# A change to a kernel

A Trainium2 kernel in raw Bass. Each change is traced through the code before it is run; then its result is given, and at the end why.

## The inputs

From the reference program:

~~~python
kernel_name = 'mk_xattn_seq_d1_seqx_r4_e59146'
_drawn_inputs = setup_inputs
def setup_inputs(seed: int=0):
    np.random.seed(seed)
    _w = jnp.asarray
    def _rec_inputs():
        import jax
        import jax.numpy as jnp
        _rk = jax.random.key(seed)
        x = -0.0002928 + 1 * jax.random.normal(jax.random.fold_in(_rk, 1), (8, 512, 256), jnp.float32)
        _lenS = 512 - jax.random.randint(jax.random.fold_in(_rk, 7), (8,), 0, max(1, 512 // 4) + 1, jnp.int32)
        _lenS2 = 1601 - jax.random.randint(jax.random.fold_in(_rk, 8), (8,), 0, max(1, 1601 // 4) + 1, jnp.int32)
        _ctx_1024P = jax.random.normal(jax.random.fold_in(_rk, 11), (8, 16, 256), jnp.float32)
        _ctx_1024c = jax.random.dirichlet(jax.random.fold_in(_rk, 511), 0.3 * jnp.ones((16,), jnp.float32), (8, 1601))
        _ctx_1024t = jnp.einsum('bsk,bkd->bsd', _ctx_1024c, _ctx_1024P)
        _ctx_1024t = _ctx_1024t * jax.lax.rsqrt(jnp.mean(jnp.square(_ctx_1024t)) + 1e-12) * 0.953939
        ctx_1024 = 4.13588e-05 + 0.999923 * (_ctx_1024t + 0.3 * jax.random.normal(jax.random.fold_in(_rk, 611), (8, 1601, 256), jnp.float32))
        return (x, ctx_1024)
    x, ctx_1024 = _rec_inputs()
    def _L0_xattn_setup():
        import jax, jax.numpy as jnp
        import numpy as np
        N_HEAD = 16
        Q_DIM = 256
        V_DIM = 256
        LN_EPS = 1e-05
        key = jax.random.key(seed)
        ks = jax.random.split(key, 13)
        b, lq, lv = (4, 256, 512)
        s_q = 1.0 / np.sqrt(Q_DIM)
        s_v = 1.0 / np.sqrt(V_DIM)
        return {'q': jax.random.normal(ks[0], (b, lq, Q_DIM), jnp.float32), 'k': jax.random.normal(ks[1], (b, lv, Q_DIM), jnp.float32), 'v': jax.random.normal(ks[2], (b, lv, V_DIM), jnp.float32), 'Wq': jax.random.normal(ks[3], (Q_DIM, Q_DIM), jnp.float32) * s_q, 'bq': jnp.zeros((Q_DIM,), jnp.float32), 'Wk': jax.random.normal(ks[4], (Q_DIM, Q_DIM), jnp.float32) * s_q, 'bk': jnp.zeros((Q_DIM,), jnp.float32), 'Wv': jax.random.normal(ks[5], (V_DIM, V_DIM), jnp.float32) * s_v, 'bv': jnp.zeros((V_DIM,), jnp.float32), 'Wo': jax.random.normal(ks[6], (V_DIM, V_DIM), jnp.float32) * s_v, 'bo': jnp.zeros((V_DIM,), jnp.float32), 'ln_g': jnp.ones((V_DIM,), jnp.float32), 'ln_b': jnp.zeros((V_DIM,), jnp.float32)}
    _L0_xattn_all = _L0_xattn_setup()
    _L0_xattn_in = {k: v for k, v in _L0_xattn_all.items() if k in ('Wq', 'bq', 'Wk', 'bk', 'Wv', 'bv', 'Wo', 'bo', 'ln_g', 'ln_b')}
    del _L0_xattn_all
    return {'x': x, 'ctx_1024': ctx_1024, 'L0_xattn_Wq': _L0_xattn_in['Wq'], 'L0_xattn_bq': _L0_xattn_in['bq'], 'L0_xattn_Wk': _L0_xattn_in['Wk'], 'L0_xattn_bk': _L0_xattn_in['bk'], 'L0_xattn_Wv': _L0_xattn_in['Wv'], 'L0_xattn_bv': _L0_xattn_in['bv'], 'L0_xattn_Wo': _L0_xattn_in['Wo'], 'L0_xattn_bo': _L0_xattn_in['bo'], 'L0_xattn_ln_g': _L0_xattn_in['ln_g'], 'L0_xattn_ln_b': _L0_xattn_in['ln_b']}
def setup_inputs(seed=0):
    import zlib
    import numpy as np
    out = dict(_drawn_inputs(seed))
    spreads = {'L0_xattn_bq': (0.0, 0.401),
     'L0_xattn_bk': (0.0, 0.8),
     'L0_xattn_bv': (0.0, 0.1),
     'L0_xattn_bo': (0.0, 0.1),
     'L0_xattn_ln_g': (1.0, 0.2),
     'L0_xattn_ln_b': (0.0, 0.1)}
    factors = {}
    for name, (base, spread) in spreads.items():
        noise = np.random.default_rng([zlib.crc32(name.encode()), seed]).standard_normal(out[name].shape)
        drawn = base * np.exp(spread * noise) if base else spread * noise
        out[name] = jnp.asarray(drawn.astype(out[name].dtype))
    for name, factor in factors.items():
        out[name] = (out[name] * factor).astype(out[name].dtype)
    return out
~~~

## The kernel

This version passes the check below. Parts that the changes do not touch are left out, as marked.

~~~python
from contextlib import ExitStack
import concourse.bass as bass
from concourse import mybir
F32 = mybir.dt.float32
F32R = mybir.dt.float32r
BF16 = mybir.dt.bfloat16
ALU = mybir.AluOpType
ACT = mybir.ActivationFunctionType
AX = mybir.AxisListType
P = 128
BANK = 512
BATCHES, QUERIES, DIM = 8, 512, 256
KEYS = 1601
HEADS, HD = 16, 16
LN_EPS = 1e-5
HALVES = DIM // P
GROUP = 4
GROUPS = HEADS // GROUP
PAIRS = GROUP // 2
QTILES = QUERIES // P
FULL = KEYS // P
REST = KEYS - FULL * P
KTILES = FULL + 1
WIDE = KEYS // BANK
EVEN = REST + REST % 2
KP = 1604
VW = HD + 1
SCALE = 1.0 / HD ** 0.5
assert QUERIES == BANK and KEYS == WIDE * BANK + REST and QTILES * EVEN <= BANK
HI, LO = 0, 1
PROD = 3 * HD
ROWS = PROD + 2
TILE = 64
PRODUCTS = [(HI, HI), (LO, HI), (HI, LO)]
KWIDE = [402, 402, 400, 400]
# ... lines 36 to 41 stand in the diff
UNITS = BATCHES * GROUPS
TILES = UNITS * KTILES
IN_BATCH = GROUPS * KTILES
LEAD = 18
# ... lines 46 to 48 left out
RING = 4
assert TILES % 2 == 0
def period(u):
    items = []
    for p in range(PAIRS):
        items += [("Y", u, p, t, c, i) for t in range(QTILES) for c in range(WIDE) for i in range(2)]
        items += [("R", u, p, 0), ("R", u, p, 1)]
    return items
# ... lines 57 to 64 stand in the diff
           + [(24 + 2 * j, ("pv", j)) for j in range(VPIECES)]
           + [(38 + 2 * j, ("pk", 1, j)) for j in range(KPIECES)])
ENDING = ([(3 + t, ("o", t)) for t in range(QTILES)] + [(8, ("n", 0)), (9, ("n", 1))]
# ... lines 68 to 70 left out
class Plan:
    def __init__(self):
        self.items = []
        maxima = []
# ... lines 75 to 91 stand in the diff
                self.gaps[s, k] = self.extras(s) if what == "extra" else self.take_maxima(what)
        self.ending = self.add([of_batch(it, BATCHES - 1) for _, it in ENDING])
        assert self.taken == len(maxima) and not self.owed
        self.at = {it: n for n, it in enumerate(self.items)}
        self.dve_items = [n for n, it in enumerate(self.items) if it[0] not in BY_ACT]
        order = list(self.dve_items)
# ... lines 98 to 106 left out
        for n, it in enumerate(self.items):
            bank = min(range(RING), key=lambda i: -1 if last[i] is None else last[i])
# ... lines 109 to 112 left out
    def add(self, items):
        n = len(self.items)
        self.items += items
        return range(n, n + len(items))
    def take_maxima(self, count):
        items = []
        for it in self.maxima[self.taken:self.taken + count]:
            items.append(it)
            self.taken += 1
            for u in [u for u in self.owed if self.taken == self.owed[u]]:
                items.append(("m", u))
                del self.owed[u]
            if is_last_maxima(it):
                self.owed[it[1]] = min(self.taken + TURN_AT, len(self.maxima))
                if self.owed[it[1]] == self.taken:
                    items.append(("m", it[1]))
                    del self.owed[it[1]]
        return self.add(items)
    def extras(self, s):
        b, at = divmod(s, IN_BATCH)
        items = []
        if b:
            items += [of_batch(it, b - 1) for tile, it in ENDING if tile in (at, at + 1)]
# ... lines 136 to 142 stand in the diff
    vunits = nc.dram_tensor("vunits", [BATCHES, GROUPS, P, KTILES * GROUP * VW], F32, kind="Internal").ap()
    with ExitStack() as stack:
        def sb(name, shape, dt):
            return stack.enter_context(nc.sbuf_tensor(name, shape, dt))
        def sem(name):
            return stack.enter_context(nc.semaphore(name))
        ident = sb("ident", [P, P], F32)
        zero = sb("zero", [P, 1], F32)
# ... lines 151 to 156 stand in the diff
        x_in = sb("x_in", [P, HALVES, QUERIES], F32)
        ctx_in = sb("ctx_in", [P, HALVES, KP], F32)
        ctxT = [sb(f"ctxT{n}", [P, HALVES, KP], F32R) for n in (HI, LO)]
        xT = [sb(f"xT{n}", [P, HALVES, QUERIES], F32R) for n in (HI, LO)]
        whole = sb("whole", [P, KP], F32)
        high = sb("high", [P, KP], F32R)
        v_stage = sb("v_stage", [P, GROUPS, KTILES, GROUP, VW], F32)
        keys = [sb(f"keys{g}", [P, PAIRS, KP], F32R) for g in range(GROUPS)]
# ... lines 165 to 168 left out
        SHIFTS = 2 * PAIRS * QTILES
        neg = [sb(f"neg{n}", [P, SHIFTS], F32) for n in range(2)]
        negT = [[sb(f"negT{n}{part}", [SHIFTS, P], F32R) for part in (HI, LO)] for n in range(2)]
        def over(tensor, start, *dims):
            n = 1
            for d in dims:
                n *= d
            names = "abc"[:len(dims)]
            return tensor[:, start:start + n].rearrange(
                f"p ({' '.join(names)}) -> p {' '.join(names)}", **dict(zip(names, dims)))
        flat = probs[:, :, :].rearrange("p a b -> p (a b)")
        w_in = over(flat, 0, 3, HALVES, DIM)
        o_out = sb("o_out", [P, GROUPS, QUERIES], F32)
# ... lines 182 to 187 stand in the diff
        ctx_flat = ctx_in[:, :, :].rearrange("p h k -> p (h k)")
        o_norm = over(ctx_flat, 0, QTILES, HEADS, HD)
        o_normT = over(ctx_flat, QTILES * DIM, QTILES, HALVES, P)
        y = sb("y", [P, QTILES, DIM], F32)
        stats = sb("stats", [P, QTILES, 6], F32)
# ... lines 193 to 199 left out
        wv_loaded = sem("wv_loaded")
# ... lines 201 to 207 left out
        bv_spread = sem("bv_spread")
        bv_timed = sem("bv_timed")
        bias_made = sem("bias_made")
        keys_ones = [sem(f"keys_ones{g}") for g in range(GROUPS)]
        weights_hi = sem("weights_hi")
# ... lines 213 to 218 stand in the diff
        ctx_split = sem("ctx_split")
        q_high = sem("q_high")
        q_split = sem("q_split")
        k_high = [sem(f"k_high{m}") for m in range(HALVES)]
        k_split = [sem(f"k_split{m}") for m in range(HALVES)]
        first_q_written = [sem(f"first_q_written{m}") for m in range(HALVES)]
# ... lines 225 to 234 stand in the diff
        kq_loaded = [sem(f"kq_loaded{g}") for g in range(GROUPS)]
        v_loaded = [sem(f"v_loaded{g}") for g in range(GROUPS)]
        item_made = sem("item_made")
        dve_took = sem("dve_took")
        act_took = sem("act_took")
# ... lines 240 to 254 left out
        out_written = sem("out_written")
        last_scaled = sem("last_scaled")
# ... lines 257 to 264 stand in the diff
        def bank_of(n):
            return ring[plan.banks[n]]
        def took(n):
            return (plan.act_number if plan.items[n][0] in BY_ACT else plan.dve_number)[n] + 1
        block = stack.enter_context(nc.Block())
        @block.sync
        def _(sp):
            def load_x(b):
                sp.dma_start(x_in[:, :, :], xT_in[b].rearrange("(h p) q -> p h q", p=P)).then_inc(x_loaded, 16)
            def load_ctx(b):
                sp.dma_start(ctx_in[:, :, :], ctxT_in[b].rearrange("(h p) k -> p h k", p=P)).then_inc(ctx_loaded, 16)
            def store_first_q():
                for m in range(HALVES):
                    cols = slice(m * QUERIES, (m + 1) * QUERIES)
                    for part, src in ((HI, q_high0), (LO, q_whole0)):
                        sp.dma_start(qparts[0, 2 * m:2 * m + 2, :, :, part * HD:(part + 1) * HD, :].rearrange(
                            "g p i r q -> (g p i) r q"), src[:, cols]).then_inc(first_q_written[m], 16)
            def store_first_k():
                for part, src in ((HI, high_f32), (LO, whole[:, :])):
                    sp.dma_start(kparts[0, 0:2, :, :, part * HD:(part + 1) * HD, :].rearrange(
                        "g p i r k -> (g p i) r k"), src).then_inc(first_k_written, 16)
# ... lines 286 to 303 left out
            def place_shift(u):
                b, g = divmod(u, GROUPS)
                sp.wait_ge(dve_took, took(plan.at["m", u]))
                n = PAIRS * QTILES
                for i in range(2):
                    for half in (HI, LO):
                        row = TILE * i + PROD + half
                        sp.dma_start(qrys[g][row:row + 1, :, :].bitcast(F32).rearrange("o p (t j) -> o (p t) j", j=P),
                                     negT[u % 2][half][i * n:(i + 1) * n, :].bitcast(F32)
                                     ).then_inc(shift_placed[g], 16)
# ... lines 314 to 350 stand in the diff
            sp.wait_ge(v_written, 16)
            load_v(0, 0)
            place_shift(0)
            load_v(0, 1)
            sp.wait_ge(first_lo, 3)
            load_ctx(1)
            sp.wait_ge(k_written[1], 16 * KQ_STORES)
            sp.wait_ge(keys_ones[2], 1)
# ... lines 359 to 361 left out
            sp.wait_ge(keys_ones[3], 1)
# ... lines 363 to 365 left out
            for b in range(BATCHES - 1):
# ... lines 367 to 388 left out
                sp.wait_ge(act_took, took(plan.at["pv", n, VPIECES - 1]))
# ... lines 390 to 408 left out
        def _(pool):
# ... lines 410 to 413 left out
            pool.wait_ge(consts_cleared, 4)
            pool.affine_select(out=ident[:, :], in_=ident[:, :], compare_op=ALU.not_equal, fill=1.0, base=0,
# ... lines 416 to 422 stand in the diff
                pool.tensor_tensor(xT[HI][:, :, :], x_in[:, :, :], zero[:, 0:1].unsqueeze(2).to_broadcast([P, HALVES, QUERIES]),
                                   ALU.add).then_inc(x_split, 1)
                pool.wait_ge(x_split, CTX_STEPS * (n - 1) + 1)
# ... lines 426 to 432 stand in the diff
                pool.wait_ge(ctx_split, CTX_STEPS * (n - 1) + 1)
                pool.tensor_tensor(ctxT[LO][:, :, :], ctx_in[:, :, :], ctxT[HI][:, :, :].bitcast(F32), ALU.subtract
                                   ).then_inc(ctx_split, 1)
            def split_projection(before, width, made_high, made):
                pool.tensor_tensor(high[:, 0:width], whole[:, 0:width], zero[:, 0:1].to_broadcast([P, width]), ALU.add
                                   ).then_inc(made_high, 1)
                pool.wait_ge(made_high, before + 1)
                pool.tensor_tensor(whole[:, 0:width].bitcast(F32R), whole[:, 0:width], high_f32[:, 0:width],
                                   ALU.subtract).then_inc(made, 1)
                pool.wait_ge(made, before + 1)
            def store_q(b):
                for m in range(HALVES):
                    cols = slice(m * QUERIES, (m + 1) * QUERIES)
                    for part, src in ((HI, high_f32), (LO, whole)):
                        pool.dma_start(qparts[b, 2 * m:2 * m + 2, :, :, part * HD:(part + 1) * HD, :].rearrange(
                            "g p i r q -> (g p i) r q"), src[:, cols]).then_inc(q_written[m], 16)
            def store_k(b, m):
                place = (k_high0, k_whole0) if b == 0 else (high_f32, whole[:, :])
                for part, src in zip((HI, LO), place):
                    pool.dma_start(kparts[b, 2 * m:2 * m + 2, :, :, part * HD:(part + 1) * HD, :].rearrange(
                        "g p i r k -> (g p i) r k"), src).then_inc(k_written[m], 16)
            def residual(b):
                pool.dma_start(y[:, :, :], x[b].rearrange("(t p) d -> p t d", p=P)).then_inc(resid_loaded, 16)
                pool.wait_ge(resid_loaded, 16 * (b + 1))
                for t in range(QTILES):
                    pool.tensor_tensor(y[:, t, :], y[:, t, :], bo_row[:, :], ALU.add).then_inc(resid_ready, 1)
            def root(b):
                for t in range(QTILES):
                    base = NORM_STEPS * QTILES * b + 2 * t
                    pool.wait_ge(mv_ready, QTILES * b + t + 1)
                    pool.tensor_tensor(rstd[:, t, 0:1], mv[:, t, 1:2], eps[:, :], ALU.add).then_inc(norm_step, 1)
# ... lines 464 to 466 left out
            def scale_and_store(b):
                for t in range(QTILES):
                    base = NORM_STEPS * QTILES * b + 2 * QTILES + 2 * t
                    pool.wait_ge(z_ready, QTILES * b + t + 1)
                    pool.tensor_tensor(y[:, t, :], y[:, t, :], g_row[:, :], ALU.mult).then_inc(norm_step, 1)
                    pool.wait_ge(norm_step, base + 1)
# ... lines 473 to 482 stand in the diff
            pool.wait_ge(k_high[1], 1)
# ... lines 484 to 489 stand in the diff
                pool.wait_ge(act_took, took(plan.at["pq", n, HALVES - 1]))
                split_projection(b, HALVES * QUERIES, q_high, q_split)
# ... lines 492 to 497 left out
                for m in range(HALVES):
                    pool.wait_ge(act_took, took(plan.at["pk", n, m, KPIECES - 1]))
# ... lines 500 to 508 left out
            residual(b + 1)
            root(BATCHES - 1)
# ... lines 511 to 545 stand in the diff
                b = it[1]
                bank = bank_of(n)
                act.wait_ge(item_made, n + 1)
                if it[0] == "pq":
# ... lines 550 to 554 left out
                    act.activation(whole[:, m * QUERIES:(m + 1) * QUERIES], bank, ACT.Identity,
                                   bias=bq_col[:, m:m + 1]).then_inc(act_took, 1)
                elif it[0] == "pk":
# ... lines 558 to 564 left out
                    elif j == 0:
                        act.wait_ge(weights_lo, 2)
                    act.activation(dst[:, KFIRST[j]:KFIRST[j] + KWIDE[j]], bank[:, 0:KWIDE[j]], ACT.Identity,
                                   bias=bk_col[:, m:m + 1]).then_inc(act_took, 1)
                elif it[0] == "pv":
# ... lines 570 to 575 left out
                    for kt in range(VTILES * j, min(VTILES * (j + 1), KTILES)):
                        rows = P if kt < FULL else REST
                        i = kt - VTILES * j
                        last = act.activation(
                            v_stage[0:rows, :, kt, :, 0:HD],
                            bank[0:rows, i * DIM:(i + 1) * DIM].rearrange(
                                "p (g h d) -> p g h d", g=GROUPS, h=GROUP), ACT.Copy)
                    last.then_inc(act_took, 1)
                else:
                    i = it[2]
                    act.activation(o_normT[:, 2 * i:2 * i + 2, :, :].rearrange("p t h q -> p (t h q)"),
# ... lines 587 to 602 stand in the diff
                rows = P if s % KTILES < FULL else REST
                n = GROUP * s + h
                act.wait_ge(scores_ready, n + 1)
# ... lines 606 to 613 left out
            def copy_out(s):
# ... lines 615 to 618 left out
                if g == 0 and b:
                    act.wait_ge(item_made, plan.at["o", b - 1, QTILES - 1] + 1)
                act.activation(o_out[:, g, :], o_bank, ACT.Copy).then_inc(o_copied, 1)
# ... lines 622 to 638 left out
        def _(dve):
            dve.memset(o_bank, 0.0).then_inc(bank_cleared, 1)
            dve.memset(v_stage[:, :, :, :, :], 1.0).then_inc(v_ones, 1)
            dve.wait_ge(first_hi, 1)
            dve.tensor_tensor(xT[LO][:, :, :], x_in[:, :, :], xT[HI][:, :, :].bitcast(F32), ALU.subtract).then_inc(first_lo, 1)
# ... lines 644 to 669 stand in the diff
            dve.wait_ge(bias_made, 1)
            dve.memset(o_bank, 0.0).then_inc(bank_cleared, 1)
            def take(n):
                it = plan.items[n]
                bank = bank_of(n)
                dve.wait_ge(item_made, n + 1)
                if it[0] == "Y":
                    _, u, p, t, c, i = it
                    dve.tensor_reduce(mx[u % 2][:, i, p, t, c:c + 1], bank, AX.X, ALU.max).then_inc(dve_took, 1)
                elif it[0] == "R":
                    _, u, p, i = it
                    dve.tensor_reduce(mx[u % 2][:, i, p, :, WIDE],
                                      bank[:, 0:QTILES * EVEN].rearrange("p (t k) -> p t k", t=QTILES)[:, :, 0:REST],
                                      AX.X, ALU.max).then_inc(dve_took, 1)
                elif it[0] == "m":
# ... lines 685 to 688 left out
                    dve.tensor_copy(negT[u % 2][HI][:, :], bank[0:SHIFTS, 0:P]).then_inc(neg_high, 1)
                elif it[0] == "o":
# ... lines 691 to 694 left out
                    dve.reciprocal(rden[:, t, :], o[:, :, HD]).then_inc(rden_ready, 1)
                    dve.wait_ge(rden_ready, QTILES * b + t + 1)
                    dve.tensor_tensor(o_norm[:, t, :, :], o[:, :, 0:HD],
                                      rden[:, t, :].unsqueeze(2).to_broadcast([P, HEADS, HD]), ALU.mult
                                      ).then_inc(dve_took, 1)
                else:
                    _, b, t = it
                    dve.wait_ge(resid_ready, QTILES * b + t + 1)
                    dve.tensor_tensor(y[:, t, :], bank[:, 0:DIM], y[:, t, :], ALU.add).then_inc(dve_took, 1)
            def finish_turn(n):
                u = plan.items[n][1]
                dve.wait_ge(neg_high, u + 1)
                dve.tensor_tensor(negT[u % 2][LO][:, :], bank_of(n)[0:SHIFTS, 0:P],
                                  negT[u % 2][HI][:, :].bitcast(F32), ALU.subtract).then_inc(dve_took, 1)
            def negate(n):
                u = plan.items[n][1]
                dve.wait_ge(dve_took, took(n))
                dve.tensor_reduce(neg[u % 2][:, :], mx[u % 2][:, :, :, :, :].rearrange("p i h t c -> p (i h t) c"), AX.X,
                                  ALU.max, negate=True).then_inc(neg_ready, 1)
            def statistics(n):
                t = plan.items[n][2]
                dve.wait_ge(dve_took, took(n))
                dve.bn_stats(stats[:, t, :], y[:, t, :]).then_inc(stats_ready, 1)
            def aggregate(n):
                _, b, t = plan.items[n]
                dve.wait_ge(stats_ready, QTILES * b + t + 1)
                dve.bn_aggr(mv[:, t, :], stats[:, t, :]).then_inc(mv_ready, 1)
            def normalise(n):
                _, b, t = plan.items[n]
# ... lines 724 to 730 stand in the diff
            for i in range(len(order) + NORM_LAG):
                at_once = kind_at(i)[0] == "m"
                if is_last_maxima(kind_at(i - 1)) and at_once:
                    negate(order[i - 1])
                if i < len(order):
# ... lines 736 to 751 left out
            for t in range(QTILES):
                dve.wait_ge(last_scaled, t + 1)
                dve.tensor_tensor(y[:, t, :], y[:, t, :], b_row[:, :], ALU.add).then_inc(last_ready, 1)
        @block.tensor
        def _(pe):
            terms = [(k, pair) for k in range(HALVES) for pair in PRODUCTS]
            def item(n):
                it = plan.items[n]
                bank = bank_of(n)
                before = plan.waits[n]
                if before is not None:
                    pe.wait_ge(act_took if plan.items[before][0] in BY_ACT else dve_took, took(before))
# ... lines 764 to 772 stand in the diff
                    mm = pe.matmul(bank, qrys[g][rows, p, t * P:(t + 1) * P],
                                   keys[g][rows, p, c * BANK:(c + 1) * BANK], start=True, stop=True)
                elif it[0] == "R":
                    _, u, p, i = it
                    g = u % GROUPS
                    rows = slice(TILE * i, TILE * i + PROD)
                    for t in range(QTILES):
                        mm = pe.matmul(bank[:, t * EVEN:(t + 1) * EVEN], qrys[g][rows, p, t * P:(t + 1) * P],
                                       keys[g][rows, p, WIDE * BANK:WIDE * BANK + EVEN], start=True, stop=True)
                elif it[0] == "m":
                    u = it[1]
                    pe.wait_ge(neg_ready, u + 1)
                    mm = pe.transpose(bank[0:SHIFTS, 0:P], neg[u % 2][:, :], ident[:, :])
                elif it[0] == "pq":
# ... lines 787 to 789 left out
                    else:
                        pe.wait_ge(first_lo, 1)
                        pe.wait_ge(weights_lo, 1)
                    for k_mm, (k, (pw, px)) in enumerate(terms):
                        mm = pe.matmul(bank, wparts[pw][:, 0, k, m * P:(m + 1) * P], xT[px][:, k, :],
                                       start=(k_mm == 0), stop=(k_mm == len(terms) - 1))
                elif it[0] == "pk":
                    _, b, m, j = it
# ... lines 798 to 808 stand in the diff
                        pe.wait_ge(weights_lo, 2)
                    for kt in range(VTILES * j, min(VTILES * (j + 1), KTILES)):
                        w = P if kt < FULL else REST
                        i = kt - VTILES * j
                        for k_mm, (k, (pc, pw)) in enumerate(terms):
                            mm = pe.matmul(bank[0:w, i * DIM:(i + 1) * DIM],
                                           ctxT[pc][:, k, kt * P:kt * P + w], wparts[pw][:, 2, k, :],
                                           start=(k_mm == 0), stop=(k_mm == len(terms) - 1))
                elif it[0] == "o":
                    _, b, t = it
                    pe.wait_ge(o_copied, GROUPS * (b + 1))
                    for g in range(GROUPS):
                        mm = pe.transpose(bank[:, g * P:(g + 1) * P], o_out[:, g, t * P:(t + 1) * P], ident[:, :])
                elif it[0] == "n":
                    _, b, i = it
                    pe.wait_ge(dve_took, took(plan.at["o", b, 2 * i + 1]))
                    for j in range(2):
                        src = o_norm[:, 2 * i + j, :, :].rearrange("p h d -> p (h d)")
                        for h in range(HALVES):
                            mm = pe.transpose(bank[:, (j * HALVES + h) * P:(j * HALVES + h + 1) * P],
                                              src[:, h * P:(h + 1) * P], ident[:, :])
                else:
                    _, b, t = it
                    pe.wait_ge(act_took, took(plan.at["n", b, t // 2]))
                    for h in range(HALVES):
                        mm = pe.matmul(bank[:, 0:DIM], o_normT[:, t, h, :], wo[:, h, :],
# ... lines 835 to 839 left out
            def scores(s, h):
# ... lines 841 to 849 left out
                rows = slice(TILE * i, TILE * i + ROWS)
                pe.matmul(s_bank[n % SBANKS][0:w, :], keys[g][rows, p, kt * P:kt * P + w], qrys[g][rows, p, :],
                          start=True, stop=True).then_inc(scores_ready, 1)
            def times_v(s):
# ... lines 854 to 857 left out
                pe.wait_ge(probs_ready, GROUP * (s + 1))
# ... lines 859 to 863 left out
                for h in range(GROUP):
                    mm = pe.matmul(o_bank[32 * h:32 * h + VW, :], vals[g][0:w, kt, h, :],
                                   probs[0:w, s % PBUFS, h * BANK:(h + 1) * BANK],
                                   start=(kt == 0), stop=(kt == KTILES - 1))
                mm.then_inc(pv_done, 1)
            pe.wait_ge(ident_made, 1)
            for n in plan.first:
                item(n)
            pe.wait_ge(bank_cleared, 1)
            pe.wait_ge(bv_spread, 1)
            pe.wait_ge(wo_loaded, 16)
# ... lines 875 to 883 stand in the diff
                items(s, 0)
                items(s, 1)
# ... lines 886 to 904 left out
def kernel(**inputs):
# ... lines 906 to 908 left out
    nc = bacc.Bacc("TRN2", target_bir_lowering=False, num_devices=1)
    laid = {"xT": np.ascontiguousarray(np.swapaxes(inputs["x"], 1, 2))}
# ... lines 911 to 916 stand in the diff
    arrays, args = {}, []
    for name, a in laid.items():
# ... lines 919 to 924 left out
~~~

## The check

Each version is built for the chip and then run in the instruction-level simulator with its race detector on. The run must end, and the outputs must be finite and agree with the reference within bounds. A version can fail by a data race, a semaphore race, a deadlock, NaN or inf, wrong values, a read of memory that it has not written, or a refusal by the build. The simulator fills memory that was never written with NaN and refuses most reads of bytes that still belong to an earlier tile.

## Change 1, to the kernel above

~~~diff
--- before.py
+++ after.py
@@ -36,6 +36,7 @@
 KFIRST = [sum(KWIDE[:j]) for j in range(4)]
 KPIECES = len(KWIDE)
 assert sum(KWIDE) == KP
+CTX_PARTS = [slice(0, KFIRST[2]), slice(KFIRST[2], KP)]
 VTILES = 2
 VPIECES = -(-KTILES // VTILES)
 PBUFS = 2
@@ -57,8 +58,8 @@
 def is_last_maxima(it):
     return it[0] == "R" and it[2:] == (PAIRS - 1, 1)
 LAST_TURN = ("m", UNITS - 1)
-BY_ACT = ("pq", "pk", "pv", "n")
-FIRST_VALUES, FIRST_MAXIMA = 3, 6
+BY_ACT = ("pq", "pk", "gk", "pv", "n")
+SOON, MAXIMA_SOON, MAXIMA_LATER = 2 * KPIECES, 2, 4
 GAPS = [(1, "extra", 1, 1), (1, 1, 1, 2)]
 PROJECT = ([(1 + m, ("pq", m)) for m in range(HALVES)]
            + [(16 + 2 * j, ("pk", 0, j)) for j in range(KPIECES)]
@@ -75,17 +76,15 @@
         for u in range(UNITS):
             maxima += period(u)
         self.maxima, self.taken, self.owed = maxima, 0, {}
-        self.first = self.add([("pq", 0, m) for m in range(HALVES)] + [("pk", 0, 0, j) for j in range(KPIECES)])
-        later = [("pv", 0, j) for j in range(VPIECES)] + [("pk", 0, 1, j) for j in range(KPIECES)]
-        self.second = self.add(later[:FIRST_VALUES])
-        later = later[FIRST_VALUES:]
-        self.ahead = range(len(self.items), len(self.items))
-        for n in range(0, len(period(0)) + LEAD, FIRST_MAXIMA):
-            self.take_maxima(min(FIRST_MAXIMA, len(period(0)) + LEAD - n))
-            self.add(later[:1])
-            later = later[1:]
-        assert not later
-        self.ahead = range(self.ahead.start, len(self.items))
+        self.first = self.add([("pq", 0, m) for m in range(HALVES)] + [("fk", 0, j) for j in range(KPIECES)])
+        later = ([("pk", 0, 0, j) for j in range(KPIECES)] + [("gk", 0, j) for j in range(KPIECES)]
+                 + [("pk", 0, 1, j) for j in range(KPIECES)] + [("pv", 0, j) for j in range(VPIECES)])
+        start = len(self.items)
+        for n, it in enumerate(later):
+            self.take_maxima(MAXIMA_SOON if n < SOON else MAXIMA_LATER)
+            self.add([it])
+        self.take_maxima(len(period(0)) + LEAD - self.taken)
+        self.ahead = range(start, len(self.items))
         self.gaps = {}
         for s in range(TILES):
             for k, what in enumerate(GAPS[s % 2]):
@@ -136,7 +135,7 @@
         if b < BATCHES - 1:
             items += [of_batch(it, b + 1) for tile, it in PROJECT if tile in (at, at + 1)]
         return self.add(items)
-def xattn_kernel(nc, xT_in, ctxT_in, x, Wq, bq, Wk, bk, Wv, bv, Wo, bo, ln_g, ln_b, out):
+def xattn_kernel(nc, xT_in, ctxT_in, bk_rows_in, x, Wq, bq, Wk, bk, Wv, bv, Wo, bo, ln_g, ln_b, out):
     plan = Plan()
     kparts = nc.dram_tensor("kparts", [BATCHES, GROUPS, PAIRS, 2, 2 * HD, KP], F32, kind="Internal").ap()
     qparts = nc.dram_tensor("qparts", [BATCHES, GROUPS, PAIRS, 2, 2 * HD, QUERIES], F32, kind="Internal").ap()
@@ -151,6 +150,7 @@
         wo = sb("wo", [P, HALVES, DIM], F32)
         wparts = [sb(f"wparts{n}", [P, 3, HALVES, DIM], F32R) for n in (HI, LO)]
         bq_col, bk_col, bv_col = (sb(n, [P, HALVES], F32) for n in ("bq_col", "bk_col", "bv_col"))
+        bk_rows = sb("bk_rows", [P, PAIRS], F32)
         bo_row, g_row, b_row = (sb(n, [P, DIM], F32) for n in ("bo_row", "g_row", "b_row"))
         minus_half = sb("minus_half", [P, 1], F32)
         eps = sb("eps", [P, 1], F32)
@@ -182,6 +182,9 @@
         o_flat = o_out[:, :, :].rearrange("p g q -> p (g q)")
         q_whole0, q_high0 = o_flat[:, 0:2 * QUERIES], o_flat[:, 2 * QUERIES:4 * QUERIES]
         k_whole0, k_high0 = flat[:, 0:KP], flat[:, 2048:2048 + KP]
+        pair_whole = flat[:, 2048:2048 + KP]
+        last_keys = keys[GROUPS - 1][:, :, :].rearrange("p a k -> p (a k)")
+        wk_rows = [over(last_keys, part * HALVES * PAIRS * P, HALVES, PAIRS, P) for part in (HI, LO)]
         bv_wide = over(vals[GROUPS - 1][:, :, :, :].rearrange("p t h w -> p (t h w)"), 0, HALVES, P)
         rden = sb("rden", [P, QTILES, HEADS], F32)
         high_f32 = high[:, :].bitcast(F32)
@@ -213,6 +216,14 @@
         weights_lo = sem("weights_lo")
         x_loaded = sem("x_loaded")
         ctx_loaded = sem("ctx_loaded")
+        first_ctx_loaded = [sem(f"first_ctx_loaded{n}") for n in range(2)]
+        rows_bias_loaded = sem("rows_bias_loaded")
+        rows_hi = sem("rows_hi")
+        rows_lo = sem("rows_lo")
+        pair_high = sem("pair_high")
+        pair_low = sem("pair_low")
+        first_q_placed = [sem(f"first_q_placed{p}") for p in range(PAIRS)]
+        first_ones_placed = sem("first_ones_placed")
         first_hi = sem("first_hi")
         first_lo = sem("first_lo")
         x_split = sem("x_split")
@@ -225,10 +236,9 @@
         first_k_written = sem("first_k_written")
         first_q_high = sem("first_q_high")
         first_q_low = sem("first_q_low")
+        first_k_made = sem("first_k_made")
         first_k_high = sem("first_k_high")
         first_k_low = sem("first_k_low")
-        first_high_placed = sem("first_high_placed")
-        first_low_placed = sem("first_low_placed")
         q_written = [sem(f"q_written{m}") for m in range(HALVES)]
         k_written = [sem(f"k_written{m}") for m in range(HALVES)]
         v_written = sem("v_written")
@@ -257,8 +267,8 @@
         last_ready = sem("last_ready")
         last_written = sem("last_written")
         KQ_DMAS = 8
-        FIRST_RUNS_Q = [(HI, 0), (LO, HD), (HI, 2 * HD)]
-        FIRST_DMAS_HI, FIRST_DMAS_LO = 2 * GROUP, 4 * GROUP
+        FIRST_RUNS_Q = [(HI, 0), (HI, 2 * HD), (LO, HD)]
+        FIRST_DMAS_Q = 2 * len(FIRST_RUNS_Q)
         KQ_STORES = 2
         CTX_STEPS = 2
         NORM_STEPS = 4
@@ -314,37 +324,40 @@
             load_x(0)
             for n, w in enumerate((Wq, Wk)):
                 sp.dma_start(w_in[:, n], w.rearrange("(h p) n -> p h n", p=P)).then_inc(weights_loaded, 16)
-            with nc.allow_non_contiguous_dma("three columns of biases"):
+            with nc.allow_non_contiguous_dma("columns of biases"):
                 for t, v in ((bq_col, bq), (bk_col, bk), (bv_col, bv)):
                     sp.dma_start(t[:, :], v.rearrange("(h p) -> p h", p=P)).then_inc(columns_loaded, 16)
-            load_ctx(0)
+                sp.dma_start(bk_rows[:, :], bk_rows_in).then_inc(rows_bias_loaded, 16)
             sp.dma_start(w_in[:, 2], Wv.rearrange("(h p) n -> p h n", p=P)).then_inc(wv_loaded, 16)
             sp.dma_start(wo[:, :, :], Wo.rearrange("(h p) n -> p h n", p=P)).then_inc(wo_loaded, 16)
-            sp.wait_ge(first_q_high, HALVES)
-            sp.wait_ge(first_q_low, 1)
             for p in range(PAIRS):
-                for i in range(2):
-                    src = slice((PAIRS * p + i) * HD, (PAIRS * p + i + 1) * HD)
-                    for part, to in FIRST_RUNS_Q:
+                for part, to in FIRST_RUNS_Q:
+                    if part == HI:
+                        sp.wait_ge(first_q_high, 1)
+                    else:
+                        sp.wait_ge(first_q_low, 1)
+                    for i in range(2):
+                        src = slice((PAIRS * p + i) * HD, (PAIRS * p + i + 1) * HD)
                         rows = slice(TILE * i + to, TILE * i + to + HD)
                         sp.dma_start(qrys[0][rows, p, :].bitcast(F32),
                                      (q_high0 if part == HI else q_whole0)[src, 0:QUERIES]
-                                     ).then_inc(first_low_placed, 16)
+                                     ).then_inc(first_q_placed[p], 16)
+            sp.wait_ge(first_q_high, HALVES)
+            store_first_q()
             sp.wait_ge(first_k_low, KPIECES)
-            sp.wait_ge(keys_ones[0], 1)
-            for p in range(PAIRS):
-                for i in range(2):
-                    src = slice((PAIRS * p + i) * HD, (PAIRS * p + i + 1) * HD)
-                    rows = slice(TILE * i + 2 * HD, TILE * i + 3 * HD)
-                    sp.dma_start(keys[0][rows, p, :].bitcast(F32), whole[src, :]).then_inc(first_low_placed, 16)
             store_first_k()
-            store_first_q()
             sp.wait_ge(first_lo, 1)
             load_x(1)
+            sp.wait_ge(dve_took, took(plan.at["fk", 0, KPIECES - 1]))
+            sp.wait_ge(pair_low, 2 * KPIECES)
+            sp.wait_ge(keys_ones[1], 1)
+            for i in range(2):
+                rows = slice(TILE * i + PROD, TILE * i + ROWS)
+                sp.dma_start(keys[0][rows, :, :].bitcast(F32), keys[1][rows, :, :].bitcast(F32)
+                             ).then_inc(first_ones_placed, 16)
             for m in range(HALVES):
                 sp.wait_ge(first_q_written[m], 16 * KQ_STORES)
             sp.wait_ge(first_k_written, 16 * KQ_STORES)
-            sp.wait_ge(keys_ones[1], 1)
             load_kq(0, 1)
             sp.wait_ge(act_took, took(plan.at["pv", 0, VPIECES - 1]))
             store_v(0)
@@ -416,7 +429,7 @@
                                pattern=[[-1, P]], channel_multiplier=1).then_inc(ident_made, 1)
             for t, v in ((bo_row, bo), (g_row, ln_g), (b_row, ln_b)):
                 pool.dma_start(t[:, :], v.partition_broadcast(P)).then_inc(rows_loaded, 16)
-            for g in range(GROUPS):
+            for g in range(1, GROUPS - 1):
                 pool.memset(keys[g][:, :, :].bitcast(F32), 1.0).then_inc(keys_ones[g], 1)
             def split_x(n):
                 pool.wait_ge(x_loaded, 16 * (n + 1))
@@ -426,7 +439,7 @@
                 pool.tensor_tensor(xT[LO][:, :, :], x_in[:, :, :], xT[HI][:, :, :].bitcast(F32), ALU.subtract
                                    ).then_inc(x_split, 1)
             def split_ctx(n):
-                pool.wait_ge(ctx_loaded, 16 * (n + 1))
+                pool.wait_ge(ctx_loaded, 16 * n)
                 pool.tensor_tensor(ctxT[HI][:, :, :], ctx_in[:, :, :],
                                    zero[:, 0:1].unsqueeze(2).to_broadcast([P, HALVES, KP]), ALU.add
                                    ).then_inc(ctx_split, 1)
@@ -473,10 +486,23 @@
                     pool.tensor_tensor(y[:, t, :], y[:, t, :], b_row[:, :], ALU.add).then_inc(norm_step, 1)
                     pool.wait_ge(norm_step, base + 2)
                     pool.dma_start(out[b, t * P:(t + 1) * P, :], y[:, t, :]).then_inc(out_written, 16)
-            pool.wait_ge(bias_made, 1)
-            residual(0)
-            pool.wait_ge(act_took, took(plan.at["pq", 0, HALVES - 1]))
-            split_x(1)
+            for j in range(KPIECES):
+                cols = slice(KFIRST[j], KFIRST[j] + KWIDE[j])
+                pool.wait_ge(act_took, took(plan.at["pk", 0, 0, j]))
+                pool.tensor_tensor(whole[:, cols].bitcast(F32R), whole[:, cols], high_f32[:, cols], ALU.subtract
+                                   ).then_inc(first_k_low, 1)
+            for j in range(KPIECES):
+                cols = slice(KFIRST[j], KFIRST[j] + KWIDE[j])
+                pool.wait_ge(act_took, took(plan.at["gk", 0, j]))
+                for i in range(2):
+                    rows = slice(TILE * i + 2 * HD, TILE * (i + 1))
+                    if j or i:
+                        pool.wait_ge(pair_low, 2 * j + i)
+                    else:
+                        pool.wait_ge(first_k_low, KPIECES)
+                    pool.tensor_tensor(keys[0][rows, 1, cols], pair_whole[rows, cols],
+                                       keys[0][rows, 1, cols].bitcast(F32), ALU.subtract).then_inc(pair_low, 1)
+            pool.wait_ge(pair_low, 2 * KPIECES)
             pool.wait_ge(act_took, took(plan.at["pk", 0, 1, KPIECES - 1]))
             pool.tensor_tensor(k_high0.bitcast(F32R), k_whole0, zero[:, 0:1].to_broadcast([P, KP]), ALU.add
                                ).then_inc(k_high[1], 1)
@@ -484,6 +510,10 @@
             pool.tensor_tensor(k_whole0.bitcast(F32R), k_whole0, k_high0, ALU.subtract).then_inc(k_split[1], 1)
             pool.wait_ge(k_split[1], 1)
             store_k(0, 1)
+            pool.memset(keys[GROUPS - 1][:, :, :].bitcast(F32), 1.0).then_inc(keys_ones[GROUPS - 1], 1)
+            pool.wait_ge(bias_made, 1)
+            residual(0)
+            split_x(1)
             split_ctx(1)
             for b in range(BATCHES - 1):
                 n = b + 1
@@ -511,35 +541,52 @@
             pool.wait_ge(out_written, 16 * QTILES * (BATCHES - 1))
         @block.scalar
         def _(act):
+            for n in range(2):
+                cols = CTX_PARTS[n]
+                act.dma_start(ctx_in[:, :, cols], ctxT_in[0].rearrange("(h p) k -> p h k", p=P)[:, :, cols]
+                              ).then_inc(first_ctx_loaded[n], 16)
             act.wait_ge(x_loaded, 16)
             act.activation(xT[HI][:, :, :], x_in[:, :, :], ACT.Copy).then_inc(first_hi, 1)
             act.wait_ge(weights_loaded, 16 * 2)
             act.activation(wparts[HI][:, 0:2, :, :], w_in[:, 0:2], ACT.Copy).then_inc(weights_hi, 1)
-            act.wait_ge(ctx_loaded, 16)
-            for j in range(0, KPIECES, 2):
-                cols = slice(KFIRST[j], KFIRST[j] + 2 * KWIDE[j])
+            act.wait_ge(weights_hi, 1)
+            for h in range(HALVES):
+                act.activation(wk_rows[HI][:, h, :, :].rearrange("p a (i r d) -> p (a i) r d", i=2, r=4),
+                               wparts[HI][:, 1, h, 0:GROUP * HD].bitcast(F32).rearrange("p (a d) -> p a d", d=HD)
+                               .unsqueeze(2).to_broadcast([P, GROUP, 4, HD]), ACT.Copy).then_inc(rows_hi, 1)
+            for n in range(2):
+                cols = CTX_PARTS[n]
+                act.wait_ge(first_ctx_loaded[n], 16)
                 act.activation(ctxT[HI][:, :, cols], ctx_in[:, :, cols], ACT.Copy).then_inc(first_hi, 1)
-            act.wait_ge(wv_loaded, 16)
-            act.activation(wparts[HI][:, 2, :, :], w_in[:, 2], ACT.Copy).then_inc(weights_hi, 1)
             act.wait_ge(columns_loaded, 16 * 3)
+            act.wait_ge(rows_bias_loaded, 16)
             def take_first(n):
                 it = plan.items[n]
-                m = it[2]
+                bank = bank_of(n)
                 act.wait_ge(item_made, n + 1)
                 if it[0] == "pq":
+                    m = it[2]
                     cols = slice(m * QUERIES, (m + 1) * QUERIES)
-                    act.activation(q_high0[:, cols].bitcast(F32R), bank_of(n), ACT.Identity, bias=bq_col[:, m:m + 1]
+                    act.activation(q_high0[:, cols].bitcast(F32R), bank, ACT.Identity, bias=bq_col[:, m:m + 1]
                                    ).then_inc(first_q_high, 1)
-                    act.activation(q_whole0[:, cols], bank_of(n), ACT.Identity, bias=bq_col[:, m:m + 1]
+                    act.activation(q_whole0[:, cols], bank, ACT.Identity, bias=bq_col[:, m:m + 1]
+                                   ).then_inc(act_took, 1)
+                    return
+                j = it[-1]
+                cols = slice(KFIRST[j], KFIRST[j] + KWIDE[j])
+                if it[0] == "fk":
+                    act.activation(keys[0][:, 0, cols], bank[:, 0:KWIDE[j]], ACT.Identity, bias=bk_rows[:, 0:1]
+                                   ).then_inc(first_k_made, 1)
+                elif it[0] == "gk":
+                    act.activation(keys[0][:, 1, cols], bank[:, 0:KWIDE[j]], ACT.Identity, bias=bk_rows[:, 1:2]
+                                   ).then_inc(pair_high, 1)
+                    act.activation(pair_whole[:, cols], bank[:, 0:KWIDE[j]], ACT.Identity, bias=bk_rows[:, 1:2]
                                    ).then_inc(act_took, 1)
                 else:
-                    j = it[3]
-                    cols = slice(KFIRST[j], KFIRST[j] + KWIDE[j])
-                    if j == 0:
-                        act.wait_ge(first_lo, 3)
-                    act.activation(high[:, cols], bank_of(n)[:, 0:KWIDE[j]], ACT.Identity, bias=bk_col[:, m:m + 1]
+                    m = it[2]
+                    act.activation(high[:, cols], bank[:, 0:KWIDE[j]], ACT.Identity, bias=bk_col[:, m:m + 1]
                                    ).then_inc(first_k_high, 1)
-                    act.activation(whole[:, cols], bank_of(n)[:, 0:KWIDE[j]], ACT.Identity, bias=bk_col[:, m:m + 1]
+                    act.activation(whole[:, cols], bank[:, 0:KWIDE[j]], ACT.Identity, bias=bk_col[:, m:m + 1]
                                    ).then_inc(act_took, 1)
             def take(n):
                 it = plan.items[n]
@@ -587,16 +634,13 @@
                                    bank, ACT.Copy).then_inc(act_took, 1)
             for n in plan.first:
                 take_first(n)
-            act.wait_ge(first_k_high, KPIECES)
-            act.wait_ge(keys_ones[0], 1)
-            for p in range(PAIRS):
-                for i in range(2):
-                    src = slice((PAIRS * p + i) * HD, (PAIRS * p + i + 1) * HD)
-                    for to in (0, HD):
-                        rows = slice(TILE * i + to, TILE * i + to + HD)
-                        act.dma_start(keys[0][rows, p, :].bitcast(F32), high_f32[src, :]).then_inc(first_high_placed, 16)
-            for n in list(plan.second) + list(plan.ahead):
-                if plan.items[n][0] in BY_ACT:
+            act.wait_ge(wv_loaded, 16)
+            act.activation(wparts[HI][:, 2, :, :], w_in[:, 2], ACT.Copy).then_inc(weights_hi, 1)
+            for n in plan.ahead:
+                it = plan.items[n]
+                if it[0] == "gk" or it[:3] == ("pk", 0, 0):
+                    take_first(n)
+                elif it[0] in BY_ACT:
                     take(n)
             act.wait_ge(k_written[1], 16 * KQ_STORES)
             def exps(s, h):
@@ -644,26 +688,35 @@
             dve.wait_ge(weights_hi, 1)
             dve.tensor_tensor(wparts[LO][:, 0:2, :, :], w_in[:, 0:2], wparts[HI][:, 0:2, :, :].bitcast(F32), ALU.subtract
                               ).then_inc(weights_lo, 1)
-            for j in range(0, KPIECES, 2):
-                cols = slice(KFIRST[j], KFIRST[j] + 2 * KWIDE[j])
-                dve.wait_ge(first_hi, 2 + j // 2)
-                made = dve.tensor_tensor(ctxT[LO][:, :, cols], ctx_in[:, :, cols],
-                                         ctxT[HI][:, :, cols].bitcast(F32), ALU.subtract)
-                made.then_inc(first_lo, 1)
-            dve.wait_ge(first_lo, 3)
+            dve.wait_ge(weights_lo, 1)
+            for h in range(HALVES):
+                dve.tensor_copy(wk_rows[LO][:, h, :, :].rearrange("p a (i r d) -> p (a i) r d", i=2, r=4),
+                                wparts[LO][:, 1, h, 0:GROUP * HD].bitcast(F32).rearrange("p (a d) -> p a d", d=HD)
+                                .unsqueeze(2).to_broadcast([P, GROUP, 4, HD])).then_inc(rows_lo, 1)
             dve.wait_ge(columns_loaded, 16 * 3)
             dve.tensor_copy(bv_wide, bv_col[:, :].unsqueeze(2).to_broadcast([P, HALVES, P])).then_inc(bv_spread, 1)
-            dve.wait_ge(bv_spread, 1)
+            for n in range(2):
+                cols = CTX_PARTS[n]
+                dve.wait_ge(first_hi, 2 + n)
+                dve.tensor_tensor(ctxT[LO][:, :, cols], ctx_in[:, :, cols], ctxT[HI][:, :, cols].bitcast(F32),
+                                  ALU.subtract).then_inc(first_lo, 1)
             dve.wait_ge(act_took, took(plan.at["pq", 0, HALVES - 1]))
             dve.tensor_tensor(q_whole0.bitcast(F32R), q_whole0, q_high0, ALU.subtract).then_inc(first_q_low, 1)
+            dve.wait_ge(rows_bias_loaded, 16)
+            for j in range(KPIECES):
+                n = plan.at["fk", 0, j]
+                cols = slice(KFIRST[j], KFIRST[j] + KWIDE[j])
+                dve.wait_ge(item_made, n + 1)
+                dve.wait_ge(first_k_made, j + 1)
+                for i in range(2):
+                    rows = slice(TILE * i + 2 * HD, TILE * (i + 1))
+                    made = dve.scalar_tensor_tensor(
+                        out=keys[0][rows, 0, cols], in0=bank_of(n)[rows, 0:KWIDE[j]], scalar=bk_rows[rows, 0:1],
+                        in1=keys[0][rows, 0, cols].bitcast(F32), op0=ALU.add, op1=ALU.subtract)
+                made.then_inc(dve_took, 1)
             dve.wait_ge(weights_hi, 2)
             dve.tensor_tensor(wparts[LO][:, 2, :, :], w_in[:, 2], wparts[HI][:, 2, :, :].bitcast(F32), ALU.subtract
                               ).then_inc(weights_lo, 1)
-            for j in range(KPIECES):
-                cols = slice(KFIRST[j], KFIRST[j] + KWIDE[j])
-                dve.wait_ge(act_took, took(plan.at["pk", 0, 0, j]))
-                dve.tensor_tensor(whole[:, cols].bitcast(F32R), whole[:, cols], high_f32[:, cols], ALU.subtract
-                                  ).then_inc(first_k_low, 1)
             dve.wait_ge(rows_loaded, 16 * 3)
             dve.wait_ge(bv_timed, 1)
             dve.tensor_tensor(bo_row[:, :], o_bank[:, 0:DIM], bo_row[:, :], ALU.add).then_inc(bias_made, 1)
@@ -724,7 +777,7 @@
                 dve.wait_ge(norm_step, NORM_STEPS * QTILES * b + 2 * t + 2)
                 dve.tensor_scalar(y[:, t, :], y[:, t, :], mv[:, t, 0:1], rstd[:, t, 1:2],
                                   ALU.subtract, ALU.mult).then_inc(z_ready, 1)
-            order = plan.dve_items
+            order = [n for n in plan.dve_items if plan.items[n][0] != "fk"]
             kinds = [plan.items[n] for n in order]
             def kind_at(i):
                 return kinds[i] if 0 <= i < len(kinds) else ("none",)
@@ -764,9 +817,13 @@
                 if it[0] == "Y":
                     _, u, p, t, c, i = it
                     b, g = divmod(u, GROUPS)
-                    if it[1:] == (0, 0, 0, 0, 0):
-                        pe.wait_ge(first_high_placed, 16 * FIRST_DMAS_HI)
-                        pe.wait_ge(first_low_placed, 16 * FIRST_DMAS_LO)
+                    if u == 0:
+                        if (t, c, i) == (0, 0, 0):
+                            pe.wait_ge(first_q_placed[p], 16 * FIRST_DMAS_Q)
+                        if p == 0 and t == 0 and i == 0:
+                            pe.wait_ge(dve_took, took(plan.at["fk", 0, min(c + 1, KPIECES - 1)]))
+                        elif (t, c, i) == (0, 0, 0):
+                            pe.wait_ge(pair_low, 2 * KPIECES)
                     elif it[2:] == (0, 0, 0, 0):
                         pe.wait_ge(kq_loaded[g], 16 * KQ_DMAS * (b + (g > 0)))
                     rows = slice(TILE * i, TILE * i + PROD)
@@ -798,11 +855,21 @@
                     if b:
                         pe.wait_ge(ctx_split, CTX_STEPS * b)
                     else:
-                        pe.wait_ge(first_lo, 2 + j // 2)
+                        pe.wait_ge(first_lo, 3)
                     cols = slice(KFIRST[j], KFIRST[j] + KWIDE[j])
                     for k_mm, (k, (pw, px)) in enumerate(terms):
                         mm = pe.matmul(bank[:, 0:KWIDE[j]], wparts[pw][:, 1, k, m * P:(m + 1) * P],
                                        ctxT[px][:, k, cols], start=(k_mm == 0), stop=(k_mm == len(terms) - 1))
+                elif it[0] in ("fk", "gk"):
+                    j = it[2]
+                    p = 0 if it[0] == "fk" else 1
+                    pe.wait_ge(rows_hi, HALVES)
+                    pe.wait_ge(rows_lo, HALVES)
+                    pe.wait_ge(first_lo, 2 + j // 2)
+                    cols = slice(KFIRST[j], KFIRST[j] + KWIDE[j])
+                    for k_mm, (k, (pw, px)) in enumerate(terms):
+                        mm = pe.matmul(bank[:, 0:KWIDE[j]], wk_rows[pw][:, k, p, :], ctxT[px][:, k, cols],
+                                       start=(k_mm == 0), stop=(k_mm == len(terms) - 1))
                 elif it[0] == "pv":
                     _, b, j = it
                     if b == 0 and j == 0:
@@ -875,9 +942,10 @@
             for h in range(HALVES):
                 mm = pe.matmul(o_bank[:, 0:DIM], bv_wide[:, h, :], wo[:, h, :], start=(h == 0), stop=(h == HALVES - 1))
             mm.then_inc(bv_timed, 1)
-            for n in list(plan.second) + list(plan.ahead):
+            for n in plan.ahead:
                 item(n)
             pe.wait_ge(bank_cleared, 2)
+            pe.wait_ge(first_ones_placed, 16 * 2)
             for s in range(0, TILES, 2):
                 scores(s, 0)
                 scores(s, 1)
@@ -911,6 +979,8 @@
     ctxT = np.zeros((BATCHES, DIM, KP), dtype=inputs["ctx_1024"].dtype)
     ctxT[:, :, 0:KEYS] = np.swapaxes(inputs["ctx_1024"], 1, 2)
     laid["ctxT"] = ctxT
+    bk = np.asarray(inputs["L0_xattn_bk"])[0:GROUP * HD].reshape(PAIRS, 2, 1, HD)
+    laid["bk_rows"] = np.ascontiguousarray(np.broadcast_to(bk, (PAIRS, 2, 4, HD)).reshape(PAIRS, P).T)
     for name in _INS:
         if name != "ctx_1024":
             laid[name] = np.ascontiguousarray(inputs[name])
~~~

### Trace

1. The hunks in order.
   - `CTX_PARTS`: columns 0:804 and 804:1604.
   - `BY_ACT` gains "gk"; `SOON`, `MAXIMA_SOON` and `MAXIMA_LATER` replace older constants.
   - `Plan`: new "fk" and "gk" items; "pk" half 1 now precedes "pv".
   - New input `bk_rows_in` and tile `bk_rows` [128,2]; views `pair_whole` over probs and `wk_rows` over keys[3].
   - New semaphores; constants for the first q placement.
   - SP: first ctx load leaves; q placement, stores and a ones copy into keys[0] change.
   - Pool: memsets only keys[1] and keys[2] at the start; `split_ctx` threshold; low parts of whole and keys[0]; later keys[3] memset; `residual` and `split_x` move.
   - ACT: two ctx DMAs, row replication, `take_first` for fk, gk and pk.
   - DVE: row replication, low rows of pair 0; `order` skips fk.
   - PE: new waits, new matmuls, `first_ones_placed`.
   - Host: `bk_rows` layout.

2. Plan counts. KTILES is 13, VPIECES 7, so `later` has 4+4+4+7 = 19 entries. Maxima taken are 8*2 + 11*4 = 60, and `period(0)` is 52, so the last call takes 52+18-60 = 10. The total is 70, as needed for LEAD. Items 0..5 are pq0, pq1 and fk0..3. The fk items are not in `BY_ACT`, so they number on the DVE; no other DVE item precedes them, giving `dve_took` 1..4. The numbering lines 98 to 106 are left out.

3. Replicated weights. Is the head mapping right? `wk_rows` column p*128 + i*64 + r*16 + d takes weight column (2p+i)*16 + d; (a i) merges because strides are 128 and 64. The q source is `(PAIRS * p + i) * HD`, the same head. Host bias is reshaped to (PAIRS,2,4,HD), then (2,128) transposed: the same index. Argument order is xT, ctxT, bk_rows, then the inputs, matching the signature as far as printed. Size is 2*2*2*128 = 1024 of 3208 columns. The mapping agrees.

4. Does anybody else write keys[3] meanwhile? The starting memset range is now 1..2. The later memset of keys[3] follows `pool.wait_ge(pair_low, 2 * KPIECES)`, whose chain includes `act_took` of gk3, hence the PE finished its last read of `wk_rows`. SP then waits `keys_ones[3]`. Writers ACT and DVE are waited by PE through `rows_hi` and `rows_lo` at 2 each. Ordered.

5. keys[0], pair 0. ACT writes all 128 partitions of `keys[0][:, 0, cols]`; then DVE waits `first_k_made` j+1 and rewrites partitions 32:64 and 96:128 with bank + bias - high. Could ACT and DVE collide on the PSUM bank? The wait puts ACT's read first; PE's refill waits `dve_took`. Is the operand mix legal? One tensor input is in PSUM and the other in SBUF, as the Trainium skill's PSUM page permits (at most one tensor input from PSUM), all starting at partition 32 or 96. The increment sits on the second of two DVE instructions; the DVE queue is strict FIFO and dispatches them in order, with the second finishing last. Rows 0:32 hold high twice and 32:48 hold low, matching q runs HI, LO, HI at 0, 16, 32.

6. Do Y reads wait enough? c=0 reads 0:512, pieces 0 and 1: fk1. c=1 reads 512:1024, through piece 2 ending 1204: fk2. c=2 reads to 1536, piece 3: min(3,3). R reads 1536:1602, piece 3. Loop order has t=0 over all c first, so later t is covered. For p=1 the first Y waits `pair_low` 8. `first_q_placed[p]` receives 3*2 = 6 DMAs, and the wait is 96. The HI placement waits `first_q_high` 1, which is m=0, exactly the columns 0:512 it copies.

7. Pair 1. ACT writes keys[0] pair 1 and `pair_whole`, `act_took` follows both; Pool subtracts with chained waits 2*j+i up to 7, and waits for 8 after the loop. `pair_whole` is flat 2048:3652 of 4096; `w_in` ends at 1536, so no overlap. Pool later overwrites the same region as `k_high0` only after `pair_low` 8. pk half 1 writes flat 0:1604 over Wv; the printed `act.wait_ge(weights_lo, 2)` at j == 0 covers the reads of Wv; its enclosing condition is partly left out.

8. Ones rows. keys[0] is no longer memset. Who writes rows 48, 49, 112 and 113 with 1.0? Two DMAs from keys[1], after `keys_ones[1]`, fk3 on DVE and `pair_low` 8, so no earlier writer lands afterwards. Total increment is 32, and PE waits `16 * 2` before scores. Y and R read rows up to 48 only. The source rows 48:50 are outside the three product runs that `load_kq` must fill, though its own lines are left out.

9. Moved pool work: `split_ctx(1)` overwrites ctxT, and pv now comes after pk half 1, so the old implied order is gone. Can Pool overwrite ctxT while pv matmuls read it? `ctx_loaded` 16 now comes only from SP's `load_ctx(1)`. SP issues it after `sp.wait_ge(act_took, took(plan.at["pv", 0, VPIECES - 1]))`, so every pv matmul is finished. That closes it. The threshold `16 * n` is right, since batch 0 uses `first_ctx_loaded`. `split_x(1)` follows the pk waits, after pq0 and pq1 on the in-order PE.

10. ctx pieces. `first_lo` counts x as 1 and the two halves as 2 and 3. fk0 and fk1 need columns below 804: value 2. fk2 and fk3 use 3; pk asks 3. ACT `first_hi` reaches 2 and 3 likewise.

11. Deadlock. pair_low needs gk0..3, at `later` indices 4..7, with at most 16 maxima before gk3, all pair 0. The first pair 1 Y is maximum 26, after that. Unit 1 maxima start after 52, at index 17; they need `load_kq(0, 1)`, which SP reaches after fk, pair_low, first q and first k stores, none of which waits for unit 1. DVE needs `weights_hi` 2 and `bv_timed`; ACT reaches Wv after the six first items, PE reaches `bv_timed` then too. Pool reaches `bias_made` late, and nothing ahead of it needs `resid_ready`. No cycle is visible.

12. Stores of first q and k: `first_k_low` 4 implies `act_took` for each pk piece and so `high`. SP waits both written semaphores before loading keys[1]. The new tile `bk_rows` is 8 bytes a partition. Matmul widths 402 and 400 stay even, and a full output has at most 402 fp32 in a bank.

13. Weighing. The riskiest new access is `split_ctx(1)` over ctxT after the reorder; it is closed by SP's pv wait before `load_ctx(1)`. The keys[0] construction closes through `dve_took`, `pair_low` and `first_ones_placed`. What remains is hidden numbering in lines left out. The forecast is that the version passes.

Verdict before the run: it passes the check (chance of passing: 83 in 100).

### Result

The version passed the check. It also gave the right result on a Trainium2 chip.

## Why change 1 passed

A near version failed with a data race:

~~~text
RaceCondition: Single-core race (core 0)
READ(ctxT0) without proper synchronization with prior op WRITE(ctxT0) which is Activation instruction #8, but this READ is only synchronized with Activation instructions through #7.
Prior Instruction I-1288 : ACT Activation wait:S[first_ctx_loaded1]>=16 out=[dt.float32r@ctxT0_set+802:[[3208, 128], [1604, 2], [1, 802]]] in=[dt.float32@ctx_in_set+802:[[3208, 128], [1604, 2], [1, 802]], 0, 1, 0] func=ActivationFunctionType.Copy  update:S[first_hi]++1
[cut]
~~~

From that version to this one:

~~~diff
--- before.py
+++ after.py
@@ -37,4 +37,5 @@
 KPIECES = len(KWIDE)
 assert sum(KWIDE) == KP
+CTX_PARTS = [slice(0, KFIRST[2]), slice(KFIRST[2], KP)]
 VTILES = 2
 VPIECES = -(-KTILES // VTILES)
@@ -496,6 +497,11 @@
                 for i in range(2):
                     rows = slice(TILE * i + 2 * HD, TILE * (i + 1))
+                    if j or i:
+                        pool.wait_ge(pair_low, 2 * j + i)
+                    else:
+                        pool.wait_ge(first_k_low, KPIECES)
                     pool.tensor_tensor(keys[0][rows, 1, cols], pair_whole[rows, cols],
                                        keys[0][rows, 1, cols].bitcast(F32), ALU.subtract).then_inc(pair_low, 1)
+            pool.wait_ge(pair_low, 2 * KPIECES)
             pool.wait_ge(act_took, took(plan.at["pk", 0, 1, KPIECES - 1]))
             pool.tensor_tensor(k_high0.bitcast(F32R), k_whole0, zero[:, 0:1].to_broadcast([P, KP]), ALU.add
@@ -537,5 +543,5 @@
         def _(act):
             for n in range(2):
-                cols = slice(n * KP // 2, (n + 1) * KP // 2)
+                cols = CTX_PARTS[n]
                 act.dma_start(ctx_in[:, :, cols], ctxT_in[0].rearrange("(h p) k -> p h k", p=P)[:, :, cols]
                               ).then_inc(first_ctx_loaded[n], 16)
@@ -550,5 +556,5 @@
                                .unsqueeze(2).to_broadcast([P, GROUP, 4, HD]), ACT.Copy).then_inc(rows_hi, 1)
             for n in range(2):
-                cols = slice(n * KP // 2, (n + 1) * KP // 2)
+                cols = CTX_PARTS[n]
                 act.wait_ge(first_ctx_loaded[n], 16)
                 act.activation(ctxT[HI][:, :, cols], ctx_in[:, :, cols], ACT.Copy).then_inc(first_hi, 1)
@@ -691,5 +697,5 @@
             dve.tensor_copy(bv_wide, bv_col[:, :].unsqueeze(2).to_broadcast([P, HALVES, P])).then_inc(bv_spread, 1)
             for n in range(2):
-                cols = slice(n * KP // 2, (n + 1) * KP // 2)
+                cols = CTX_PARTS[n]
                 dve.wait_ge(first_hi, 2 + n)
                 dve.tensor_tensor(ctxT[LO][:, :, cols], ctx_in[:, :, cols], ctxT[HI][:, :, cols].bitcast(F32),
~~~

The place most easily broken is the split of the first ctx load against the pieces that the PE reads. `fk` and `gk` wait `pe.wait_ge(first_lo, 2 + j // 2)`, so j = 0 and j = 1 both proceed at 2, which vouches only for the first part. Piece 1 covers columns 402:804.

`CTX_PARTS = [slice(0, KFIRST[2]), slice(KFIRST[2], KP)]` cuts at 804, so that part holds all of piece 1.

The near version cut at `KP // 2` = 802. Columns 802 and 803 then belonged to the second part. The message fits: its ACT write covers 802 columns from offset 802 and waits `first_ctx_loaded1`, while the READ of ctxT0 is ordered only through #7, likely the first part's copy, reached through the DVE's wait on `first_hi` of 2. The reader is cut off; the piece 1 `fk` matmul is likely. The rule comes from the code: a wait must cover every column read.

The `pair_low` waits are a separate guard. Pool cores are counted from the start partition, so operands at 32 and 96 and the later full-height write of `k_high0` put different cores on the same partitions. `pool.wait_ge(pair_low, 2 * KPIECES)` orders that write. The printed message does not show that hazard (not run).

The trace in hindsight. The forecast was right. Step 10 decided it: "fk0 and fk1 need columns below 804: value 2", matched to the 0:804 part noted in step 1.



Recounted: 19 later items, 60 maxima plus 10 giving 70, 96 for q placement, `pair_low` up to 8, and 32 for the ones rows.

Step 7 found the `pair_low` order before `k_high0`, from the shared region, though not the Pool core overlap.

Steps 2, 3, 7 and 8 leaned partly on left-out lines: item numbering, the order of `_INS` and the call, the `pk` destination and the condition on its wait, and `load_kq`. The pass settles these for the checker, and the deadlock doubt of step 11; the chip run gave the right result as well.

To carry over. When a load is split into parts whose semaphore count releases several reader pieces, compare each part's last column with the last column of every piece that its count releases.
